# A change to a kernel

A Trainium2 kernel in Tile for eight cores. Each change is traced through the code before it is run; then its result is given, and at the end why.

## The inputs

From the reference program:

~~~python
kernel_name = 'mk_seq_preln_d1_jaxref_r8_71c02e'
~~~

The reference program's inputs, by name, type and shape, before any split over the cores:

~~~text
L0_attn_x: bfloat16 [2, 1024, 256]
L0_attn_q_kernel: bfloat16 [256, 256]
L0_attn_k_kernel: bfloat16 [256, 64]
L0_attn_v_kernel: bfloat16 [256, 64]
L0_attn_out_kernel: bfloat16 [256, 256]
L0_ffn_gate_w: bfloat16 [60, 256]
L0_ffn_shared_gate_w: bfloat16 [1, 256]
L0_ffn_w13: bfloat16 [60, 352, 256]
L0_ffn_w2: bfloat16 [60, 256, 176]
L0_ffn_se_gate_up_w: bfloat16 [1408, 256]
L0_ffn_se_down_w: bfloat16 [256, 704]
~~~

## The kernel

This version passes the check below. Parts that the changes do not touch are left out, as marked.

~~~python
import numpy as np
import ml_dtypes
import concourse.bass as bass
from concourse import mybir
BF = mybir.dt.bfloat16
F32 = mybir.dt.float32
ACTF = mybir.ActivationFunctionType
OP = mybir.AluOpType
AX = mybir.AxisListType
SP_ = 16
U_ = 3
CAP = SP_ * U_
CT = CAP // 2
JH = 4
NEG = -1.0e30
POSB = 1.0e30
def input_shard_spec():
    return {"L0_attn_x": ("core_a", None, None)}
def bc(ap, axis, n):
    a = ap.unsqueeze(axis)
    shape = list(a.shape)
    shape[axis] = n
    return a.to_broadcast(shape)
def kernel(tc, ins, outs):
# ... lines 25 to 32 left out
    ktab_d = nc.inline_tensor(tab * np.float32(1e3), name="rope_k")
# ... lines 34 to 38 left out
    with ExitStack() as es:
        cp = es.enter_context(tc.sbuf_pool(name="consts", bufs=1))
        wp = es.enter_context(tc.sbuf_pool(name="work", bufs=1))
        pp = es.enter_context(tc.sbuf_pool(name="probs", bufs=3))
        nat = es.enter_context(tc.sbuf_pool(name="nat", bufs=1))
        def sb(shape, dt, name):
            return cp.tile(shape, dt, name=name)
        def nb(shape, dt, name):
            return nat.tile(shape, dt, name=name)
        xo = sb([128, 2, 256], BF, "xo")
        xa = cp.tile([128, 8, 256], BF, name="xa", tag="sh1")
# ... lines 50 to 95 left out
        SG = sb([128, 2, 1408], BF, "SGT")
        SD = sb([128, 6, 256], BF, "SDT")
# ... lines 98 to 107 left out
        TB = sb([128, 2, 8, 128], BF, "TB")
        SB_ = sb([128, 2, 128], BF, "SGB")
# ... lines 110 to 114 left out
        PIECES = [(0, 1, 2, 3), (4, 5), (6, 7)]
        PIECE_OF = {e: (k, n) for k, es_ in enumerate(PIECES) for n, e in enumerate(es_)}
# ... lines 117 to 121 left out
        NP = len(PIECES)
        kpad = cp.tile([128, 8, 4, 32], BF, name="kpad", tag="shd")
# ... lines 124 to 129 left out
        GT = sb([128, 2, 66], BF, "GT")
        hs = sb([128, 6, 256], BF, "hs")
        hhi = [sb([128, 8 * CAP], BF, f"hhi{b}") for b in range(2)]
        iot = sb([128, CT, 64], BF, "iot")
        nc.gpsimd.iota(iot[:], pattern=[[1, CT], [0, 64]], base=1, channel_multiplier=0, allow_small_or_imprecise_dtypes=True)
        nc.gpsimd.memset(GT[:, :, 65:66], -1.0 / 256)
        nc.gpsimd.memset(hs[0:64, 5, :], 0.0)
        for b in range(2):
            nc.gpsimd.memset(hhi[b][0:64], 0.0)
        PE_ACT = {mybir.EngineType.PE, mybir.EngineType.Activation}
# ... lines 140 to 142 left out
        rs = sb([128, 2, 10], F32, "rs")
        lt = sb([128, 2, 10], F32, "lt")
        xTo = sb([128, 2, 2, 128], BF, "xTo")
        xT = cp.tile([128, 8, 2, 128], BF, name="xT", tag="sh2")
        KT = sb([128, 8, 128], BF, "KT")
        QT = sb([128, 2, 512], BF, "QT")
        kvs = cp.tile([128, 5, 128], F32, name="kvs", tag="sh0")
        q1s = sb([128, 256], F32, "q1s")
        COL = {("q", 0): 0, ("q", 1): 4}
        for kt in range(8):
            COL[("k", kt)] = 1 + kt if kt < 3 else 2 + kt
        def sumsq(col, src):
            nc.scalar.activation(scr[:], src, ACTF.Square, accum_out=ms[:, col:col + 1])
        P0 = tc.tile_pool(name="ps0", bufs=1, space=bass.MemoryType.PSUM)
        p0 = P0.__enter__()
        tpa = p0.tile([128, 3, 2, 128], BF, name="tpa", tag="b0")
        mps = p0.tile([128, 512], F32, name="mps", tag="b1")
        tpo = p0.tile([128, 2, 2, 128], BF, name="tpo", tag="b3")
        tpc = p0.tile([128, 2, 128], BF, name="tpc", tag="b4")
        pq1 = p0.tile([128, 512], F32, name="pq1", tag="b5")
        pka = p0.tile([128, 512], F32, name="pka", tag="b6")
        pq0 = p0.tile([128, 512], F32, name="pq0", tag="b7")
        kva = pka[:, 0:387].rearrange("p (k f) -> p k f", k=3)
        def kv_mm(view, k0, n):
            for k in range(n):
                for c in range(2):
                    nc.tensor.matmul(view[:, k, :], xT[:, k0 + k, c, :], wext[:, c, 256:385],
                                     start=(k == 0 and c == 0), stop=(c == 1), skip_group_check=True)
        def q_mm(dst, i):
            for c in range(2):
                nc.tensor.matmul(dst[:, 0:257], xTo[:, i, c, :], wext[:, c, 0:257], start=(c == 0), stop=(c == 1))
        def kmean(view):
            return view[:, :, 0:1].rearrange("p k o -> p (k o)")
        sqk = sb([128, 8, 64], F32, "sqk")
        mvs = sb([128, 4, 2], F32, "mvs")
        m2b = sb([128, 6], F32, "m2b")
        nc.gpsimd.memset(m2b[:], 0.0)
        def bn(i, src):
            bs = wp.tile([128, 6], F32, name=f"bn{i}")
            nc.vector.bn_stats(bs[:], src)
            return bs
        def powers(lo, hi):
            nc.scalar.activation(lt[:, :, lo:hi], st[:, :, lo:hi], ACTF.Ln)
            nc.scalar.activation(rs[:, :, lo:hi], lt[:, :, lo:hi], ACTF.Exp, scale=-0.5)
        def rope_k(k0, n, view, col):
            cs = wp.tile([128, n, 32], F32, name=f"cs{k0}")
            nc.vector.tensor_tensor(cs[:], ck[:, k0:k0 + n, :], bc(rs[:, 1, col:col + n], 2, 32), OP.mult)
            v = view.rearrange("p k (h f) -> p k h f", f=16)
            r1 = wp.tile([128, n, 4, 16], F32, name=f"r1k{k0}")
            r2 = wp.tile([128, n, 4, 16], F32, name=f"r2k{k0}")
            nc.vector.tensor_tensor(r1[:], v, bc(cs[:, :, 0:16], 2, 4), OP.mult)
            nc.vector.tensor_tensor(r2[:, :, :, 0:8], v[:, :, :, 8:16], bc(cs[:, :, 16:24], 2, 4), OP.mult)
            nc.vector.tensor_tensor(r2[:, :, :, 8:16], v[:, :, :, 0:8], bc(cs[:, :, 24:32], 2, 4), OP.mult)
            nc.vector.tensor_tensor(kpad[:, k0:k0 + n, :, 0:16], r1[:], r2[:], OP.add)
        def v_scale(k0, n, view, col):
            rv = bc(rs[:, 0, col:col + n], 2, 64).rearrange("p k (h f) -> p k h f", f=16)
            nc.vector.tensor_tensor(vaug[:, k0:k0 + n, :, 0:16], view.rearrange("p k (h f) -> p k h f", f=16), rv, OP.mult)
        def rope_q(i, v):
            cs = wp.tile([128, 32], F32, name=f"csq{i}")
            nc.vector.tensor_scalar(cs[:], cq[:, i, :], rs[:, 1, COL[("q", i)]:COL[("q", i)] + 1], None, OP.mult)
            r1 = wp.tile([128, 16, 16], F32, name="q1")
            r2 = wp.tile([128, 16, 16], F32, name="q2")
            nc.vector.tensor_tensor(r1[:], v, bc(cs[:, 0:16], 1, 16), OP.mult)
            nc.vector.tensor_tensor(r2[:, :, 0:8], v[:, :, 8:16], bc(cs[:, 16:24], 1, 16), OP.mult)
            nc.vector.tensor_tensor(r2[:, :, 8:16], v[:, :, 0:8], bc(cs[:, 24:32], 1, 16), OP.mult)
            nc.vector.tensor_tensor(
                qpad[:, i, :, :, 0:16].rearrange("p g k f -> p k g f"),
                r1[:].rearrange("p (k g) f -> p k g f", k=4),
                r2[:].rearrange("p (k g) f -> p k g f", k=4), OP.add)
        def k_transpose(tk, k0, n):
            for k in range(n):
                nc.tensor.transpose(tk[:, k, :], kpad[:, k0 + k].rearrange("p k f -> p (k f)"), idb)
            nc.vector.tensor_copy(KT[:, k0:k0 + n, :], tk[:])
        def q_transpose(tq, i, eng):
            for g in range(4):
                nc.tensor.transpose(tq[:, g * 128:(g + 1) * 128], qpad[:, i, g].rearrange("p k f -> p (k f)"), idb)
            evac(eng, QT[:, i, :], tq[:])
        def evac(eng, dst, src):
            if eng is nc.scalar:
                nc.scalar.copy(dst, src)
            else:
                nc.vector.tensor_copy(dst, src)
        def late_k_stats():
            ve = st[:, 0, 5:10]
            nc.vector.tensor_tensor(m2b[:], m2b[:], m2b[:], OP.mult)
            nc.vector.tensor_scalar(ve, ms[:, 5:10], 1.0 / 256, 1e-5, OP.mult, OP.add)
            nc.vector.tensor_reduce(st[:, 1, 5:10], sqk[:, 3:8, :], AX.X, OP.add)
            nc.vector.tensor_tensor(ve, ve, m2b[:, 1:6], OP.subtract)
            nc.vector.tensor_tensor(st[:, 1, 5:10], st[:, 1, 5:10], ve, OP.add)
        def late_q_stats():
            b_ = bn(4, xo[:, 1, :])
            mv1 = wp.tile([128, 2], F32, name="mv1")
            nc.vector.bn_aggr(mv1[:], b_[:])
            nc.vector.tensor_scalar(st[:, 0, 4:5], mv1[:, 1:2], 1e-5, None, OP.add)
            nc.vector.scalar_tensor_tensor(scr[:], q1s[:], 3906.25, q1s[:], OP.mult, OP.mult)
            nc.vector.tensor_reduce(st[:, 1, 4:5], scr[:], AX.X, OP.add)
            nc.vector.tensor_tensor(st[:, 1, 4:5], st[:, 1, 4:5], st[:, 0, 4:5], OP.add)
        order = ExitStack()
        order.enter_context(tc.manual_schedule(engines=PE_ACT | {mybir.EngineType.DVE}))
        if True:
            nc.vector.memset(kpad[:], 0.0)
            nc.vector.tensor_scalar(idbt[:], dif[:], 0.0, None, OP.is_equal)
            nc.vector.memset(qpad[:], 0.0)
            nc.vector.tensor_scalar(uppt[:], dif[:], 0.0, None, OP.is_gt)
            bns = [bn(k, xa[:, k, :]) for k in range(3)]
            for kt in range(3):
                for c in range(2):
                    nc.tensor.transpose(tpa[:, kt, c, :], xa[:, kt, c * 128:(c + 1) * 128], idb)
            nc.scalar.copy(xT[:, 0:3], tpa[:])
            mpk = p0.tile([128, 128], F32, name="mpk", tag="b2")
            for c in range(2):
                nc.tensor.matmul(mpk[:], avgt[:], wqkv[:, c, 256:384], start=(c == 0), stop=(c == 1))
            b_ = bn(3, xo[:, 0, :])
            for c in range(2):
                nc.vector.tensor_tensor(wext[:, c, 257:385], wqkv[:, c, 256:384], mpk[:], OP.subtract)
            for i in range(2):
                for c in range(2):
                    nc.tensor.transpose(tpo[:, i, c, :], xo[:, i, c * 128:(c + 1) * 128], idb)
            nc.scalar.copy(xTo[:], tpo[:])
            for c in range(2):
                nc.tensor.matmul(mps[:, 0:256], avgt[:], wqkv[:, c, 0:256], start=(c == 0), stop=(c == 1))
            kv_mm(kva, 0, 3)
            for k in range(3):
                nc.vector.bn_aggr(mvs[:, 1 + k, :], bns[k][:])
            nc.scalar.activation(sqk[:, 0:3, :], kva[:, :, 1:65], ACTF.Square, scale=125.0)
            for c in range(2):
                nc.vector.tensor_tensor(wext[:, c, 0:256], wqkv[:, c, 0:256], mps[:, 0:256], OP.subtract)
            nc.vector.tensor_scalar(st[:, 0, 1:4], mvs[:, 1:4, 1:2].rearrange("p k o -> p (k o)"), 1e-5, None, OP.add)
            nc.vector.tensor_reduce(st[:, 1, 1:4], sqk[:, 0:3, :], AX.X, OP.add)
            nc.vector.tensor_tensor(st[:, 1, 1:4], st[:, 1, 1:4], st[:, 0, 1:4], OP.add)
            q_mm(pq0, 0)
            sumsq(COL[("k", 3)], xa[:, 3, :])
            nc.scalar.activation(scr[:], pq0[:, 0:256], ACTF.Square, scale=62.5, accum_out=st[:, 1, 0:1])
            powers(1, 4)
            sumsq(COL[("k", 4)], xa[:, 4, :])
            nc.vector.bn_aggr(mvs[:, 0, :], b_[:])
            nc.vector.tensor_scalar(st[:, 0, 0:1], mvs[:, 0, 1:2], 1e-5, None, OP.add)
            nc.vector.tensor_tensor(st[:, 1, 0:1], st[:, 1, 0:1], st[:, 0, 0:1], OP.add)
            powers(0, 1)
            tpb = p0.tile([128, 4, 2, 128], BF, name="tpb", tag="b2")
            for kt in range(4):
                for c in range(2):
                    nc.tensor.transpose(tpb[:, kt, c, :], xa[:, 3 + kt, c * 128:(c + 1) * 128], idb)
            for c in range(2):
                nc.tensor.transpose(tpc[:, c, :], xa[:, 7, c * 128:(c + 1) * 128], idb)
            nc.scalar.copy(xT[:, 3:7], tpb[:])
            nc.scalar.copy(xT[:, 7], tpc[:])
            sumsq(COL[("k", 5)], xa[:, 5, :])
            rope_k(0, 3, kva[:, :, 1:65], 1)
            pkb = p0.tile([128, 512], F32, name="pkb", tag="b3")
            pkc = p0.tile([128, 512], F32, name="pkc", tag="b4")
            kvb = pkb[:, 0:387].rearrange("p (k f) -> p k f", k=3)
            kvc = pkc[:, 0:258].rearrange("p (k f) -> p k f", k=2)
            tk = p0.tile([128, 3, 128], BF, name="tk", tag="b0")
            tq = p0.tile([128, 512], BF, name="tq", tag="b1")
            for k in range(3):
                nc.tensor.transpose(tk[:, k, :], kpad[:, k].rearrange("p k f -> p (k f)"), idb)
            nc.scalar.copy(KT[:, 0:3, :], tk[:])
            sumsq(COL[("k", 6)], xa[:, 6, :])
            sumsq(COL[("k", 7)], xa[:, 7, :])
            kv_mm(kvb, 3, 3)
            nc.scalar.activation(sqk[:, 3:6, :], kvb[:, :, 1:65], ACTF.Square, scale=125.0)
            kv_mm(kvc, 6, 2)
            nc.scalar.activation(sqk[:, 6:8, :], kvc[:, :, 1:65], ACTF.Square, scale=125.0)
            rope_q(0, pq0[:, 0:256].rearrange("p (h f) -> p h f", f=16))
            nc.vector.tensor_copy(m2b[:, 1:4], kmean(kvb))
            nc.vector.tensor_copy(m2b[:, 4:6], kmean(kvc))
            q_transpose(tq, 0, nc.vector)
            q_mm(pq1, 1)
            nc.scalar.copy(kvs[:, 0:3, :], kvb[:, :, 1:129])
            nc.scalar.copy(kvs[:, 3:5, :], kvc[:, :, 1:129])
            late_k_stats()
            powers(5, 10)
            nc.scalar.copy(q1s[:], pq1[:, 0:256])
            v_scale(0, 3, kva[:, :, 65:129], 1)
        P0.__exit__(None, None, None)
        pm = es.enter_context(tc.tile_pool(name="psM", bufs=1, space=bass.MemoryType.PSUM, reuse_waits="tile"))
        PS = tc.tile_pool(name="psS", bufs=2, space=bass.MemoryType.PSUM, reuse_waits="tile")
        ps = PS.__enter__()
        sumG = sb([128, 65], F32, "sumG")
        def tr(p, off, n, src, rows=128):
            nc.tensor.transpose(p[0:n, off:off + rows], src, idb[0:rows, 0:rows])
        def job_gate():
            def ev_(p, eng):
                for c in range(2):
                    evac(eng, GT[:, c, 0:64].rearrange("p (j d) -> p d j", d=8), p[:, c * 128:c * 128 + 64].rearrange("p (d j) -> p d j", d=8))
                    evac(eng, GT[:, c, 64:65], p[:, c * 128 + 64:c * 128 + 65])
            return [lambda p, c=c: tr(p, c * 128, 128, gn[:, c * 128:(c + 1) * 128]) for c in range(2)], ev_
        jobs = [job_gate()]
        def small_job():
            if jobs:
                t_ = pm.tile([128, 512], BF, name="tw", tag="M")
                trs, ev_ = jobs.pop(0)
                for f in trs:
                    f(t_[:])
                ev_(t_[:], nc.vector)
# ... lines 339 to 341 left out
        D = [sb([128, CT, 64], BF, f"D{i}") for i in range(2)]
        DW = [sb([128, 8, 32, 8], BF, f"DW{i}") for i in range(2)]
        nc.gpsimd.memset(DW[0][:, :, CT:32, :], 0.0)
        nc.gpsimd.memset(DW[1][:, :, 0:32 - CT, :], 0.0)
        mask = sb([128, 2, 64], BF, "mask")
        lg = sb([128, 2, 65], F32, "lg")
        badm = sb([128, 160], BF, "badm")
        flf = sb([1, 1], F32, "flf")
        fli = sb([1, 1], mybir.dt.int32, "fli")
        posm = sb([128, 2, 64], BF, "posm")
        cw = sb([128, 2, 64], BF, "cw")
        sig = sb([128, 2], F32, "sig")
        rstd = sb([128, 2], F32, "rstd")
        nrs = sb([128, 2], F32, "nrs")
        def chain(i, O, exact=False):
            late = i == 1 and not exact
            Ov = O[:, 0:272].rearrange("p (h f) -> p h f", f=17)
            enc = wp.tile([128, 16, 16], BF, name="enc")
            rec = wp.tile([128, 16], F32, name="rec")
            nc.vector.reciprocal(rec[:], Ov[:, :, 16:17].rearrange("p h o -> p (h o)"))
            nc.vector.tensor_tensor(enc[:], Ov[:, :, 0:16], bc(rec[:], 2, 16), OP.mult)
            if not exact:
                bv = badm[:, i * 16:i * 16 + 16]
                b1 = wp.tile([128, 16], BF, name="b1")
                nc.gpsimd.tensor_scalar(b1[:], rec[:], 1e-18, None, OP.is_lt)
                nc.gpsimd.tensor_scalar(bv, rec[:], 1e18, None, OP.is_gt)
                nc.gpsimd.tensor_tensor(bv, bv, b1[:], OP.add)
            yield
            encv = enc[:].rearrange("p h f -> p (h f)")
            te = pm.tile([128, 2, 128], BF, name="te", tag="M")
            for c in range(2):
                nc.tensor.transpose(te[:, c, :], encv[:, c * 128:(c + 1) * 128], idb)
            encT = wp.tile([128, 2, 128], BF, name="encT")
            nc.vector.tensor_copy(encT[:], te[:])
            yield
            pT = pm.tile([128, 2, 128], F32, name="pT", tag="O" if late else "M")
            for fc in range(2):
                nc.tensor.matmul(pT[:, fc, :], idb, xTo[:, i, fc, :], start=(fc == 0), stop=False, skip_group_check=True)
            for fc in range(2):
                for c in range(2):
                    nc.tensor.matmul(pT[:, fc, :], wo[:, c, fc * 128:(fc + 1) * 128], encT[:, c, :],
                                     start=False, stop=(c == 1), skip_group_check=True)
            hi = wp.tile([128, 2, 128], BF, name="hi")
            lo = wp.tile([128, 2, 128], BF, name="lo")
            nc.vector.tensor_copy(hi[:], pT[:])
            nc.vector.tensor_tensor(lo[:], pT[:], hi[:], OP.subtract)
            if late:
                emit_x1(i, encT)
            yield
            pg = pm.tile([128, 66], F32, name="pg", tag="O" if late else "M")
            nc.tensor.matmul(pg[:], onest[0:1, :], padt[:], start=True, stop=False)
            for k, t_ in enumerate((hi, lo)):
                for c in range(2):
                    nc.tensor.matmul(pg[:], t_[:, c, :], GT[:, c, :], start=False, stop=(k == 1 and c == 1))
            nc.vector.scalar_tensor_tensor(lg[:, i, :], sumG[:], pg[:, 65:66], pg[:, 0:65], OP.mult, OP.add)
            m8 = wp.tile([128, 8], F32, name="m8")
            nc.vector.max(m8[:], lg[:, i, 0:64])
            top = wp.tile([128, 1], F32, name="top")
            nc.gpsimd.tensor_copy(top[:], m8[:, 0:1])
            nc.vector.memset(m8[:, 4:8], NEG)
            rp = wp.tile([128, 64], F32, name="rp")
            nc.vector.match_replace(rp[:], m8[:], lg[:, i, 0:64], POSB)
            nc.vector.tensor_scalar(mask[:, i, :], rp[:], POSB, None, OP.is_equal)
            yield
            pos = pm.tile([128, 64], F32, name="pos", tag="M")
            nc.tensor.matmul(pos[:], uppt[:], mask[:, i, :], start=True, stop=True)
            nc.vector.scalar_tensor_tensor(posm[:, i, :], pos[:], 1.0, mask[:, i, :], OP.add, OP.mult)
            for jh in range(2):
                sl_ = slice(jh * 32, jh * 32 + 32)
                nc.vector.tensor_tensor(D[i][:, :, sl_], iot[:, :, sl_], bc(posm[:, i, sl_], 1, CT), OP.is_equal)
            yield
            if not late:
                emit_x1(i, encT, exact)
                yield
                yield
                emit_xhT(i, nc.vector, "M")
                yield
            nm = wp.tile([128, 1], F32, name="nm")
            pe = wp.tile([128, 64], F32, name="pe")
            sm = wp.tile([128, 1], F32, name="sm")
            r_ = rstd[:, i:i + 1]
            nc.gpsimd.tensor_tensor(nm[:], top[:], nrs[:, i:i + 1], OP.mult)
            if not exact:
                nc.gpsimd.tensor_scalar(badm[:, 32 + i * 64:96 + i * 64], posm[:, i, :], float(CT), None, OP.is_gt)
            nc.scalar.activation(pe[:], lg[:, i, 0:64], ACTF.Exp, bias=nm[:], scale=r_, accum_out=sm[:])
            nc.scalar.activation(sig[:, i:i + 1], lg[:, i, 64:65], ACTF.Exp, scale=nrs[:, i:i + 1])
            yield
            nc.vector.tensor_scalar(sig[:, i:i + 1], sig[:, i:i + 1], 1.0, None, OP.add)
            nc.vector.reciprocal(sig[:, i:i + 1], sig[:, i:i + 1])
            nc.vector.reciprocal(sm[:], sm[:])
            nc.vector.tensor_scalar(cw[:, i, :], pe[:], sm[:], None, OP.mult)
            yield
            s0 = 0 if i == 0 else 32 - CT
            nc.gpsimd.tensor_tensor(DW[i][:, :, s0:s0 + CT, :].rearrange("p j s d -> p s j d"), D[i][:].rearrange("p s (j d) -> p s j d", d=8),
                                    bc(cw[:, i, :], 1, CT).rearrange("p s (j d) -> p s j d", d=8), OP.mult)
            yield
        def gate_sums():
            q = pm.tile([128, 65], F32, name="sgp", tag="M")
            for c in range(2):
                nc.tensor.matmul(q[:], onest[:], GT[:, c, 0:65], start=(c == 0), stop=(c == 1))
            nc.vector.tensor_copy(sumG[:], q[:])
        def emit_x1(i, encT, exact=False):
            late = i == 1 and not exact
            pj = pm.tile([128, 256], F32, name="pj", tag="M")
            nc.tensor.matmul(pj[:], idb, xo[:, i, :], start=True, stop=False)
            for c in range(2):
                nc.tensor.matmul(pj[:], encT[:, c, :], wo[:, c, :], start=False, stop=(c == 1))
            nmr = wp.tile([128, 1], F32, name="nmr")
            if late:
                s1 = wp.tile([128, 2], F32, name="s1")
                nc.scalar.activation(x1[:, i, :], pj[:], ACTF.Identity, accum_out=s1[:, 0:1])
                nc.scalar.activation(scr[:], pj[:], ACTF.Square, accum_out=s1[:, 1:2])
                nc.gpsimd.tensor_scalar(nmr[:], s1[:, 0:1], -1.0 / 256, None, OP.mult)
                m2 = wp.tile([128, 1], F32, name="mm2")
                nc.gpsimd.tensor_tensor(m2[:], nmr[:], nmr[:], OP.mult)
                v_ = wp.tile([128, 1], F32, name="vv")
                nc.gpsimd.tensor_scalar(v_[:], s1[:, 1:2], 1.0 / 256, 1e-5, OP.mult, OP.add)
                nc.gpsimd.tensor_tensor(v_[:], v_[:], m2[:], OP.subtract)
                l_ = wp.tile([128, 1], F32, name="ll")
                nc.scalar.activation(l_[:], v_[:], ACTF.Ln)
                nc.scalar.activation(rstd[:, i:i + 1], l_[:], ACTF.Exp, scale=-0.5)
                nc.gpsimd.tensor_tensor(nmr[:], nmr[:], rstd[:, i:i + 1], OP.mult)
                nc.scalar.activation(xh[:, i, :], x1[:, i, :], ACTF.Identity, bias=nmr[:], scale=rstd[:, i:i + 1])
            else:
                nc.vector.tensor_copy(x1[:, i, :], pj[:])
                bs = wp.tile([128, 6], F32, name="bs")
                nc.vector.bn_stats(bs[:], x1[:, i, :])
                mv = wp.tile([128, 2], F32, name="mv")
                nc.vector.bn_aggr(mv[:], bs[:])
                nc.vector.tensor_scalar(mv[:, 1:2], mv[:, 1:2], 1e-5, None, OP.add)
                nc.gpsimd.tensor_tensor(rstd[:, i:i + 1], mv[:, 1:2], mhalf[:], OP.pow)
                nc.vector.tensor_scalar(xh[:, i, :], x1[:, i, :], mv[:, 0:1], rstd[:, i:i + 1], OP.subtract, OP.mult)
            nc.gpsimd.tensor_scalar(nrs[:, i:i + 1], rstd[:, i:i + 1], -1.0, None, OP.mult)
        def emit_xhT(i, eng, tag):
            tx = pm.tile([128, 2, 128], BF, name="tx", tag=tag)
            for c in range(2):
                nc.tensor.transpose(tx[:, c, :], xh[:, i, c * 128:(c + 1) * 128], idb)
            evac(eng, xhT[:, :, i * 128:(i + 1) * 128], tx[:])
        def dispatch_mm(part, p):
            i, jh, c, dh = part
            nc.tensor.matmul(p.rearrange("p (d j s) -> p d j s", d=4, j=JH), xh[:, i, c * 128:(c + 1) * 128],
                             D[i][:].rearrange("p s (j d) -> p d j s", d=8)[:, dh * 4:dh * 4 + 4, jh * JH:jh * JH + JH, :],
                             start=True, stop=True)
        def dispatch_ev(part, p, eng):
            i, jh, c, dh = part
            dst = xs[jh][:].rearrange("p d (c j i s) -> p d c j i s", c=2, j=JH, i=2)[:, dh * 4:dh * 4 + 4, c, :, i, :]
            evac(eng, dst, p.rearrange("p (d j s) -> p d j s", d=4, j=JH))
        def dispatch_one(part, eng, tag="M"):
            p = pm.tile([128, 4 * JH * CT], F32, name="dpe", tag=tag)
            dispatch_mm(part, p[:])
            dispatch_ev(part, p[:], eng)
        def bank(k, shape, dt, name):
            return pb.tile(shape, dt, name=name, tag=f"a{k}")
        def dispatch_bank(part, eng, k):
            p = bank(k, [128, 4 * JH * CT], F32, "dpb")
            dispatch_mm(part, p[:])
            dispatch_ev(part, p[:], eng)
        def send(jh):
            n = cc.remote_dma_broadcast_einops(xr[jh][:], xs[jh][:], remote_sem=cc.sems[jh], rearrange="R p S f -> S p R f")
            cc.wait_inc(cc.sems[jh], n, acquire=[xr[jh][:]])
        sh = sb([128, 2, 256], F32, "sh")
        def shared_tile(b):
            return [bank(k, [128, 512], F32, f"sp{k}") for k in range(b, b + 3)]
        def shared_mm(i, p, lo, hi):
            for n in range(lo, hi):
                k, q = (n // 4, n % 4) if n < 8 else (2, n - 8)
                m = n if n < 4 else n + 1 if n < 8 else (4, 9, 10)[q]
                for c in range(2):
                    w_ = SB_[:, c, :] if m == 10 else SG[:, c, (m // 5) * 704 + (m % 5) * 128:(m // 5) * 704 + (m % 5 + 1) * 128]
                    nc.tensor.matmul(p[k][:, q * 128:(q + 1) * 128], w_, xhT[:, c, i * 128:(i + 1) * 128],
                                     start=(q == 0 and c == 0), stop=(c == 1), skip_group_check=True)
        def shared_act(i, p):
            sl = wp.tile([128, 6, 128], BF, name="sl", bufs=2)
            tok = slice(i * 128, (i + 1) * 128)
            nc.scalar.activation(sl[:, 0:4, :].rearrange("p m f -> p (m f)"), p[0][:], ACTF.Silu)
            nc.scalar.activation(sl[:, 4, :], p[2][:, 0:128], ACTF.Silu)
            nc.scalar.activation(sl[64:128, 5, :], p[2][0:64, 256:384], ACTF.Silu)
            nc.vector.tensor_tensor(hs[:, 0:4, tok], sl[:, 0:4, :], p[1][:].rearrange("p (m f) -> p m f", m=4), OP.mult)
            nc.vector.tensor_tensor(hs[:, 4, tok], sl[:, 4, :], p[2][:, 128:256], OP.mult)
            nc.vector.tensor_tensor(hs[64:128, 5, tok], sl[64:128, 5, :], p[2][64:128, 256:384], OP.mult)
        def shared():
            for i in range(2):
                p = shared_tile(0)
                shared_mm(i, p, 0, 11)
                shared_act(i, p)
        def shared_down(i, k):
            p = bank(k, [128, 256], F32, "sd")
            for m in range(6):
                nc.tensor.matmul(p[:], hs[:, m, i * 128:(i + 1) * 128], SD[:, m, :], start=(m == 0), stop=(m == 5))
            nc.vector.scalar_tensor_tensor(sh[:, i, :], p[:], sig[:, i:i + 1], x1[:, i, :], OP.mult, OP.add)
        def combine_t(i, h, eng, k):
            p = bank(k, [128, 4, 2, 128], BF, "dtp")
            for j in range(4):
                for b in range(2):
                    nc.tensor.transpose(p[:, j, b, :], DW[i][:, h * 4 + j, b * SP_:(b + 1) * SP_, :].rearrange("p s d -> p (s d)"), idb)
            evac(eng, DT[:, h * 4:h * 4 + 4, 2 * i:2 * i + 2, :], p[:])
        units = [(i, kt, kv) for i in range(2) for kt in range(8) for kv in range(4)]
        groups = [units[a:a + 3] for a in range(0, 64, 3)]
        Ot = [None, None]
        def emit_s(g):
            s = ps.tile([128, 3, 512], F32, name="s", tag="S")
            for n, (i, kt, kv) in enumerate(g):
                r = slice(32 * kv, 32 * kv + 16)
                nc.tensor.matmul(s[:, n, :], KT[r, kt, :], QT[r, i, :], start=True, stop=True)
            return s
        def emit_e(g, s):
            p = pp.tile([128, 3, 512], BF, name="p")
            nc.scalar.activation(p[:, 0:len(g)], s[:, 0:len(g)], ACTF.Exp)
            return p
        def emit_pv(todo):
            for (i, kt, kv), p, n in todo:
                if Ot[i] is None:
                    Ot[i] = pm.tile([128, 512], F32, name="O", tag="O")
                for gg in range(4):
                    h = kv * 4 + gg
                    nc.tensor.matmul(Ot[i][:, h * 17:(h + 1) * 17], p[:, n, gg * 128:(gg + 1) * 128],
                                     vaug[:, kt, kv, :], start=(kt == 0 and h == 0), stop=(kt == 7),
                                     skip_group_check=True)
        if True:
            S = {0: emit_s(groups[0]), 1: emit_s(groups[1])}
            ch = None
            held = []
            early = [(0, jh, c, dh) for jh in range(2) for c in range(2) for dh in range(2)]
            for gi, g in enumerate(groups):
                p = emit_e(g, S.pop(gi))
                if gi == 0:
                    rope_k(3, 5, kvs[:, :, 0:64], 5)
                elif gi == 4:
                    powers(4, 5)
                if gi + 2 < len(groups):
                    S[gi + 2] = emit_s(groups[gi + 2])
                todo = held + [(u, p, n) for n, u in enumerate(g)]
                held = []
# ... lines 575 to 578 left out
                    emit_pv(todo)
                if gi == 0:
                    pass
                elif gi == 1:
                    tk = pm.tile([128, 5, 128], BF, name="tk2", tag="M")
                    k_transpose(tk, 3, 5)
                    v_scale(3, 5, kvs[:, :, 64:128], 5)
                    late_q_stats()
                elif gi == 4:
                    small_job()
                    rope_q(1, q1s[:].rearrange("p (h f) -> p h f", f=16))
                elif gi == 6:
                    tq = pm.tile([128, 512], BF, name="tq2", tag="M")
# ... lines 592 to 596 left out
                elif gi == 10:
                    ch = chain(0, Ot[0])
                    next(ch)
                elif ch is not None:
                    if next(ch, "end") == "end":
                        ch = None
                if 18 <= gi <= 19:
                    dispatch_one(early.pop(0), nc.vector)
        order.close()
        PS.__exit__(None, None, None)
        pb = es.enter_context(tc.tile_pool(name="psB", bufs=1, space=bass.MemoryType.PSUM, reuse_waits="tile"))
        cc = es.enter_context(tc.collective(
# ... lines 609 to 612 left out
        DT = cp.tile([128, 8, 4, 128], BF, name="DT", tag="shd")
        if True:
            emit_pv(todo)
            ch = chain(1, Ot[1])
            ea, ed = nc.scalar, nc.vector
            next(ch)
            dispatch_bank(early.pop(0), ea, 0)
            dispatch_bank(early.pop(0), ea, 1)
            next(ch)
            dispatch_bank(early.pop(0), ea, 2)
            next(ch)
            dispatch_bank(early.pop(0), ea, 0)
            next(ch)
            sp0 = shared_tile(3)
            shared_mm(0, sp0, 0, 3)
            dispatch_bank(early.pop(0), ea, 1)
            shared_mm(0, sp0, 3, 11)
            next(ch)
            emit_xhT(1, ea, "O")
            dispatch_bank(early.pop(0), ea, 2)
            parts = [(1, jh, c, dh) for jh in range(2) for c in range(2) for dh in range(2)]
            dispatch_bank(parts[0], ea, 0)
            dispatch_bank(parts[1], ed, 1)
            dispatch_one(parts[2], ea, "M")
            dispatch_one(parts[3], ed, "O")
            send(0)
            next(ch)
            nc.scalar.preload_act_table_set("silu_and_others")
            sp1 = shared_tile(0)
            dispatch_one(parts[4], ed, "M")
            shared_mm(1, sp1, 0, 3)
            dispatch_one(parts[5], ed, "O")
            shared_mm(1, sp1, 3, 6)
            dispatch_one(parts[6], ed, "M")
            shared_mm(1, sp1, 6, 11)
            dispatch_one(parts[7], ed, "O")
            send(1)
            shared_act(0, sp0)
            shared_act(1, sp1)
        ys = [cp.tile([8 * SP_, len(p_) * U_ * 256], BF, name=f"ys{h}", tag=f"sh{h}") for h, p_ in enumerate(PIECES)]
        NR = 8 * CAP
        def gate_up(e):
            jh, jj = e // JH, e % JH
            xv = xr[jh][:].rearrange("p r (c j s) -> p c j s r", c=2, j=JH)
            p = [bank(k + 3 - 3 * (e % 2), [128, NR], F32, f"ep{k}") for k in range(3)]
            for b in range(3):
                for c in range(2):
                    w_ = T13[:, c, e * 352:(e + 1) * 352].rearrange("p (a f) -> p a f", a=2)
                    w_ = TB[:, c, e, :] if b == 2 else w_[:, b, 0:128]
                    nc.tensor.matmul(p[b][:], w_, xv[:, c, jj], start=(c == 0), stop=(c == 1))
            sl = wp.tile([128, 2, NR], BF, name="esl", bufs=2)
            nc.scalar.activation(sl[:, 0, :], p[0][:], ACTF.Silu)
            nc.scalar.activation(sl[64:128, 1, :], p[2][0:64], ACTF.Silu)
            h = wp.tile([128, NR], BF, name="eh", bufs=2)
            hh = hhi[e % 2]
            nc.vector.tensor_tensor(h[:], sl[:, 0, :], p[1][:], OP.mult)
            nc.vector.tensor_tensor(hh[64:128], sl[64:128, 1, :], p[2][64:128], OP.mult)
            return h, hh
        def down(e, h, hh):
            y0 = pm.tile([8 * SP_, 2, 256], F32, name="y0", tag="O")
            y1 = pm.tile([8 * SP_, 256], F32, name="y1", tag="M")
            for u in range(U_):
                dst = y0[:, u, :] if u < 2 else y1[:]
                sl_ = slice(u * 8 * SP_, (u + 1) * 8 * SP_)
                nc.tensor.matmul(dst, h[:, sl_], T2a[:, e, :], start=True, stop=False)
                nc.tensor.matmul(dst, hh[:, sl_], T2b[:, e, :], start=False, stop=True)
            k, n = PIECE_OF[e]
            yv = ys[k][:].rearrange("p (j u f) -> p j u f", u=U_, f=256)
            nc.scalar.copy(yv[:, n, 0:2, :], y0[:])
            nc.vector.tensor_copy(yv[:, n, 2, :], y1[:])
            if n == len(PIECES[k]) - 1:
# ... lines 684 to 686 left out
        def combine(ks, pc, i):
            todo = [(k, n, e, b) for k in ks for n, e in enumerate(PIECES[k]) for b in range(2)]
            for x_, (k, n, e, b) in enumerate(todo):
                yv = yr[k][:].rearrange("p (j u f) -> p j u f", u=U_, f=256)
                nc.tensor.matmul(pc, DT[:, e, 2 * i + b, :], yv[:, n, i + b, :], start=(x_ == 0), stop=(x_ == len(todo) - 1))
        def make_flag(k):
            q = bank(k, [1, 160], F32, "flp")
            nc.tensor.matmul(q[:], onest[:, 0:1], badm[:], start=True, stop=True)
            nc.vector.tensor_reduce(flf[:], q[:], AX.X, OP.max)
            nc.vector.tensor_copy(fli[:], flf[:])
        def fallback():
            for i in range(2):
                Of = pm.tile([128, 512], F32, name="Of", tag="O")
                for h in range(16):
                    kv, g = h // 4, h % 4
                    r = slice(32 * kv, 32 * kv + 16)
                    s = [bank(b, [128, 512], F32, f"fs{b}") for b in range(2)]
                    mx = wp.tile([128, 3], F32, name="fmx")
                    for b in range(2):
                        nc.tensor.matmul(s[b][:], QT[r, i, g * 128:(g + 1) * 128],
                                         KT[r, b * 4:b * 4 + 4, :].rearrange("p k f -> p (k f)"), start=True, stop=True)
                        nc.vector.tensor_reduce(mx[:, b:b + 1], s[b][:], AX.X, OP.max)
                    nc.vector.tensor_reduce(mx[:, 2:3], mx[:, 0:2], AX.X, OP.max)
                    nc.vector.tensor_scalar(mx[:, 2:3], mx[:, 2:3], -1.0, None, OP.mult)
                    p = pp.tile([128, 3, 512], BF, name="p")
                    for b in range(2):
                        nc.scalar.activation(p[:, b, :], s[b][:], ACTF.Exp, bias=mx[:, 2:3])
                    pt = pm.tile([128, 8, 128], BF, name="fpt", tag="M")
                    for k in range(8):
                        nc.tensor.transpose(pt[:, k, :], p[:, k // 4, (k % 4) * 128:(k % 4 + 1) * 128], idb)
                    q = pp.tile([128, 3, 512], BF, name="p")
                    nc.vector.tensor_copy(q[:, 0:2, :].rearrange("p b f -> p (b f)"), pt[:].rearrange("p k f -> p (k f)"))
                    for k in range(8):
                        nc.tensor.matmul(Of[:, h * 17:(h + 1) * 17], q[:, k // 4, (k % 4) * 128:(k % 4 + 1) * 128], vaug[:, k, kv, :],
                                         start=(h == 0 and k == 0), stop=(k == 7), skip_group_check=True)
                for _ in chain(i, Of, exact=True):
                    pass
            shared()
            shared_down(0, 0)
            shared_down(1, 1)
            cwf = wp.tile([128, 2, 64], F32, name="cwf")
            nc.vector.tensor_tensor(cwf[:], cw[:], mask[:], OP.mult)
            for d in range(8):
                for j in range(d % 2, 8):
                    e = (d * 15) // 2 + j
                    nat_ = pp.tile([128, 3, 512], BF, name="p")
# ... lines 733 to 737 left out
                    tr_ = pp.tile([128, 3, 512], BF, name="p")
                    tv = tr_[:].rearrange("p b f -> p (b f)")
                    for c in range(2):
                        t_ = pm.tile([128, 512], BF, name="ftw", tag="M")
# ... lines 742 to 744 left out
                    t_ = pm.tile([128, 512], BF, name="ftw", tag="M")
# ... lines 746 to 757 left out
                    hb = pp.tile([128, 3, 512], BF, name="p")
# ... lines 759 to 761 left out
                    y = pm.tile([128, 2, 256], F32, name="fy", tag="O")
# ... lines 763 to 807 left out
~~~

## The check

Each version is built for the chip and then run in the instruction-level simulator with its race detector on. The run must end, and the outputs must be finite and agree with the reference within bounds. A version can fail by a data race, a semaphore race, a deadlock, NaN or inf, wrong values, a read of memory that it has not written, or a refusal by the build. The simulator fills memory that was never written with NaN and refuses most reads of bytes that still belong to an earlier tile. Tile gives a tile its slot at its first write; tiles of one tag take their slots in the order in which the code first writes them, while other ready work may be reordered; a deadlock over slots is found when the kernel is built.

## Change 1, to the kernel above

~~~diff
--- before.py
+++ after.py
@@ -146,7 +146,7 @@
         xT = cp.tile([128, 8, 2, 128], BF, name="xT", tag="sh2")
         KT = sb([128, 8, 128], BF, "KT")
         QT = sb([128, 2, 512], BF, "QT")
-        kvs = cp.tile([128, 5, 128], F32, name="kvs", tag="sh0")
+        kvs = cp.tile([128, 5, 129], F32, name="kvs", tag="sh0")
         q1s = sb([128, 256], F32, "q1s")
         COL = {("q", 0): 0, ("q", 1): 4}
         for kt in range(8):
@@ -155,13 +155,14 @@
             nc.scalar.activation(scr[:], src, ACTF.Square, accum_out=ms[:, col:col + 1])
         P0 = tc.tile_pool(name="ps0", bufs=1, space=bass.MemoryType.PSUM)
         p0 = P0.__enter__()
+        pka = p0.tile([128, 512], F32, name="pka", tag="b6")
+        pq1 = p0.tile([128, 512], F32, name="pq1", tag="b5")
+        mpk = p0.tile([128, 128], F32, name="mpk", tag="b2")
+        pq0 = p0.tile([128, 512], F32, name="pq0", tag="b7")
         tpa = p0.tile([128, 3, 2, 128], BF, name="tpa", tag="b0")
         mps = p0.tile([128, 512], F32, name="mps", tag="b1")
+        tpc = p0.tile([128, 2, 128], BF, name="tpc", tag="b4")
         tpo = p0.tile([128, 2, 2, 128], BF, name="tpo", tag="b3")
-        tpc = p0.tile([128, 2, 128], BF, name="tpc", tag="b4")
-        pq1 = p0.tile([128, 512], F32, name="pq1", tag="b5")
-        pka = p0.tile([128, 512], F32, name="pka", tag="b6")
-        pq0 = p0.tile([128, 512], F32, name="pq0", tag="b7")
         kva = pka[:, 0:387].rearrange("p (k f) -> p k f", k=3)
         def kv_mm(view, k0, n):
             for k in range(n):
@@ -249,7 +250,6 @@
                 for c in range(2):
                     nc.tensor.transpose(tpa[:, kt, c, :], xa[:, kt, c * 128:(c + 1) * 128], idb)
             nc.scalar.copy(xT[:, 0:3], tpa[:])
-            mpk = p0.tile([128, 128], F32, name="mpk", tag="b2")
             for c in range(2):
                 nc.tensor.matmul(mpk[:], avgt[:], wqkv[:, c, 256:384], start=(c == 0), stop=(c == 1))
             b_ = bn(3, xo[:, 0, :])
@@ -305,16 +305,14 @@
             kv_mm(kvc, 6, 2)
             nc.scalar.activation(sqk[:, 6:8, :], kvc[:, :, 1:65], ACTF.Square, scale=125.0)
             rope_q(0, pq0[:, 0:256].rearrange("p (h f) -> p h f", f=16))
-            nc.vector.tensor_copy(m2b[:, 1:4], kmean(kvb))
-            nc.vector.tensor_copy(m2b[:, 4:6], kmean(kvc))
             q_transpose(tq, 0, nc.vector)
             q_mm(pq1, 1)
-            nc.scalar.copy(kvs[:, 0:3, :], kvb[:, :, 1:129])
-            nc.scalar.copy(kvs[:, 3:5, :], kvc[:, :, 1:129])
+            nc.scalar.copy(kvs[:, 0:3, :], kvb[:])
+            nc.scalar.copy(kvs[:, 3:5, :], kvc[:])
+            nc.vector.tensor_copy(m2b[:, 1:6], kmean(kvs[:]))
             late_k_stats()
-            powers(5, 10)
-            nc.scalar.copy(q1s[:], pq1[:, 0:256])
             v_scale(0, 3, kva[:, :, 65:129], 1)
+            nc.vector.tensor_copy(q1s[:], pq1[:, 0:256])
         P0.__exit__(None, None, None)
         pm = es.enter_context(tc.tile_pool(name="psM", bufs=1, space=bass.MemoryType.PSUM, reuse_waits="tile"))
         PS = tc.tile_pool(name="psS", bufs=2, space=bass.MemoryType.PSUM, reuse_waits="tile")
@@ -345,20 +343,38 @@
         nc.gpsimd.memset(DW[1][:, :, 0:32 - CT, :], 0.0)
         mask = sb([128, 2, 64], BF, "mask")
         lg = sb([128, 2, 65], F32, "lg")
-        badm = sb([128, 160], BF, "badm")
+        badm = sb([128, 161], BF, "badm")
         flf = sb([1, 1], F32, "flf")
         fli = sb([1, 1], mybir.dt.int32, "fli")
         posm = sb([128, 2, 64], BF, "posm")
         cw = sb([128, 2, 64], BF, "cw")
         sig = sb([128, 2], F32, "sig")
+        sms = sb([128, 2], F32, "sms")
+        pes = sb([128, 2, 64], F32, "pes")
         rstd = sb([128, 2], F32, "rstd")
         nrs = sb([128, 2], F32, "nrs")
+        def weights(i, exact, lg, top, late):
+            nm = wp.tile([128, 1], F32, name="nm")
+            pe = pes[:, i, :]
+            sm = sms[:, i:i + 1]
+            r_ = rstd[:, i:i + 1]
+            nc.gpsimd.tensor_tensor(nm[:], top[:], nrs[:, i:i + 1], OP.mult)
+            if not exact and not late:
+                nc.gpsimd.tensor_scalar(badm[:, 32 + i * 64:96 + i * 64], posm[:, i, :], float(CT), None, OP.is_gt)
+            if not late:
+                yield
+            nc.scalar.activation(pes[:, i, :], lg[:, i, 0:64], ACTF.Exp, bias=nm[:], scale=r_, accum_out=sms[:, i:i + 1])
+            nc.scalar.activation(sig[:, i:i + 1], lg[:, i, 64:65], ACTF.Exp, scale=nrs[:, i:i + 1])
+            if late:
+                return
+            yield
         def chain(i, O, exact=False):
             late = i == 1 and not exact
             Ov = O[:, 0:272].rearrange("p (h f) -> p h f", f=17)
             enc = wp.tile([128, 16, 16], BF, name="enc")
             rec = wp.tile([128, 16], F32, name="rec")
-            nc.vector.reciprocal(rec[:], Ov[:, :, 16:17].rearrange("p h o -> p (h o)"))
+            sums = Ov[:, :, 16:17].rearrange("p h o -> p (h o)")
+            nc.vector.reciprocal(rec[:], sums)
             nc.vector.tensor_tensor(enc[:], Ov[:, :, 0:16], bc(rec[:], 2, 16), OP.mult)
             if not exact:
                 bv = badm[:, i * 16:i * 16 + 16]
@@ -385,9 +401,11 @@
             lo = wp.tile([128, 2, 128], BF, name="lo")
             nc.vector.tensor_copy(hi[:], pT[:])
             nc.vector.tensor_tensor(lo[:], pT[:], hi[:], OP.subtract)
-            if late:
+            if not exact:
                 emit_x1(i, encT)
             yield
+            if not late and not exact:
+                yield
             pg = pm.tile([128, 66], F32, name="pg", tag="O" if late else "M")
             nc.tensor.matmul(pg[:], onest[0:1, :], padt[:], start=True, stop=False)
             for k, t_ in enumerate((hi, lo)):
@@ -398,38 +416,44 @@
             nc.vector.max(m8[:], lg[:, i, 0:64])
             top = wp.tile([128, 1], F32, name="top")
             nc.gpsimd.tensor_copy(top[:], m8[:, 0:1])
-            nc.vector.memset(m8[:, 4:8], NEG)
-            rp = wp.tile([128, 64], F32, name="rp")
-            nc.vector.match_replace(rp[:], m8[:], lg[:, i, 0:64], POSB)
-            nc.vector.tensor_scalar(mask[:, i, :], rp[:], POSB, None, OP.is_equal)
+            if late:
+                nc.vector.tensor_scalar(mask[:, i, :], lg[:, i, 0:64], m8[:, 3:4], None, OP.is_ge)
+            else:
+                nc.vector.memset(m8[:, 4:8], NEG)
+                rp = wp.tile([128, 64], F32, name="rp")
+                nc.vector.match_replace(rp[:], m8[:], lg[:, i, 0:64], POSB)
+                nc.vector.tensor_scalar(mask[:, i, :], rp[:], POSB, None, OP.is_equal)
             yield
+            if late:
+                for _ in weights(i, exact, lg, top, late):
+                    pass
             pos = pm.tile([128, 64], F32, name="pos", tag="M")
             nc.tensor.matmul(pos[:], uppt[:], mask[:, i, :], start=True, stop=True)
             nc.vector.scalar_tensor_tensor(posm[:, i, :], pos[:], 1.0, mask[:, i, :], OP.add, OP.mult)
             for jh in range(2):
                 sl_ = slice(jh * 32, jh * 32 + 32)
                 nc.vector.tensor_tensor(D[i][:, :, sl_], iot[:, :, sl_], bc(posm[:, i, sl_], 1, CT), OP.is_equal)
-            yield
-            if not late:
-                emit_x1(i, encT, exact)
+                if late:
+                    yield
+            if late:
+                nc.gpsimd.tensor_scalar(badm[:, 32 + i * 64:96 + i * 64], posm[:, i, :], float(CT), None, OP.is_gt)
+                cnt = wp.tile([128, 1], F32, name="cnt")
+                nc.vector.tensor_reduce(cnt[:], mask[:, i, :], AX.X, OP.add)
+                nc.gpsimd.tensor_scalar(badm[:, 160:161], cnt[:], 4.0, None, OP.not_equal)
+            else:
                 yield
-                yield
+                if exact:
+                    emit_x1(i, encT, exact)
                 emit_xhT(i, nc.vector, "M")
                 yield
-            nm = wp.tile([128, 1], F32, name="nm")
-            pe = wp.tile([128, 64], F32, name="pe")
-            sm = wp.tile([128, 1], F32, name="sm")
-            r_ = rstd[:, i:i + 1]
-            nc.gpsimd.tensor_tensor(nm[:], top[:], nrs[:, i:i + 1], OP.mult)
-            if not exact:
-                nc.gpsimd.tensor_scalar(badm[:, 32 + i * 64:96 + i * 64], posm[:, i, :], float(CT), None, OP.is_gt)
-            nc.scalar.activation(pe[:], lg[:, i, 0:64], ACTF.Exp, bias=nm[:], scale=r_, accum_out=sm[:])
-            nc.scalar.activation(sig[:, i:i + 1], lg[:, i, 64:65], ACTF.Exp, scale=nrs[:, i:i + 1])
+            if not late:
+                for _ in weights(i, exact, lg, top, late):
+                    yield
             yield
             nc.vector.tensor_scalar(sig[:, i:i + 1], sig[:, i:i + 1], 1.0, None, OP.add)
             nc.vector.reciprocal(sig[:, i:i + 1], sig[:, i:i + 1])
-            nc.vector.reciprocal(sm[:], sm[:])
-            nc.vector.tensor_scalar(cw[:, i, :], pe[:], sm[:], None, OP.mult)
+            nc.vector.reciprocal(sms[:, i:i + 1], sms[:, i:i + 1])
+            nc.vector.tensor_scalar(cw[:, i, :], pes[:, i, :], sms[:, i:i + 1], None, OP.mult)
             yield
             s0 = 0 if i == 0 else 32 - CT
             nc.gpsimd.tensor_tensor(DW[i][:, :, s0:s0 + CT, :].rearrange("p j s d -> p s j d"), D[i][:].rearrange("p s (j d) -> p s j d", d=8),
@@ -565,7 +589,8 @@
             for gi, g in enumerate(groups):
                 p = emit_e(g, S.pop(gi))
                 if gi == 0:
-                    rope_k(3, 5, kvs[:, :, 0:64], 5)
+                    powers(5, 10)
+                    rope_k(3, 5, kvs[:, :, 1:65], 5)
                 elif gi == 4:
                     powers(4, 5)
                 if gi + 2 < len(groups):
@@ -582,7 +607,7 @@
                 elif gi == 1:
                     tk = pm.tile([128, 5, 128], BF, name="tk2", tag="M")
                     k_transpose(tk, 3, 5)
-                    v_scale(3, 5, kvs[:, :, 64:128], 5)
+                    v_scale(3, 5, kvs[:, :, 65:129], 5)
                     late_q_stats()
                 elif gi == 4:
                     small_job()
@@ -626,29 +651,29 @@
             sp0 = shared_tile(3)
             shared_mm(0, sp0, 0, 3)
             dispatch_bank(early.pop(0), ea, 1)
-            shared_mm(0, sp0, 3, 11)
+            shared_mm(0, sp0, 3, 7)
             next(ch)
-            emit_xhT(1, ea, "O")
-            dispatch_bank(early.pop(0), ea, 2)
+            nc.scalar.preload_act_table_set("silu_and_others")
+            shared_mm(0, sp0, 7, 11)
             parts = [(1, jh, c, dh) for jh in range(2) for c in range(2) for dh in range(2)]
-            dispatch_bank(parts[0], ea, 0)
+            dispatch_bank(parts[0], ed, 0)
             dispatch_bank(parts[1], ed, 1)
             dispatch_one(parts[2], ea, "M")
-            dispatch_one(parts[3], ed, "O")
+            dispatch_one(parts[3], ea, "O")
             send(0)
+            emit_xhT(1, ed, "M")
             next(ch)
-            nc.scalar.preload_act_table_set("silu_and_others")
             sp1 = shared_tile(0)
-            dispatch_one(parts[4], ed, "M")
-            shared_mm(1, sp1, 0, 3)
+            dispatch_one(early.pop(0), ea, "O")
+            shared_mm(1, sp1, 0, 8)
+            dispatch_one(parts[4], ea, "M")
+            shared_act(0, sp0)
+            shared_mm(1, sp1, 8, 11)
             dispatch_one(parts[5], ed, "O")
-            shared_mm(1, sp1, 3, 6)
-            dispatch_one(parts[6], ed, "M")
-            shared_mm(1, sp1, 6, 11)
+            shared_act(1, sp1)
+            dispatch_one(parts[6], ea, "M")
             dispatch_one(parts[7], ed, "O")
             send(1)
-            shared_act(0, sp0)
-            shared_act(1, sp1)
         ys = [cp.tile([8 * SP_, len(p_) * U_ * 256], BF, name=f"ys{h}", tag=f"sh{h}") for h, p_ in enumerate(PIECES)]
         NR = 8 * CAP
         def gate_up(e):
@@ -690,7 +715,7 @@
                 yv = yr[k][:].rearrange("p (j u f) -> p j u f", u=U_, f=256)
                 nc.tensor.matmul(pc, DT[:, e, 2 * i + b, :], yv[:, n, i + b, :], start=(x_ == 0), stop=(x_ == len(todo) - 1))
         def make_flag(k):
-            q = bank(k, [1, 160], F32, "flp")
+            q = bank(k, [1, 161], F32, "flp")
             nc.tensor.matmul(q[:], onest[:, 0:1], badm[:], start=True, stop=True)
             nc.vector.tensor_reduce(flf[:], q[:], AX.X, OP.max)
             nc.vector.tensor_copy(fli[:], flf[:])
~~~

### Trace

1. The diff, hunk by hunk.
- `kvs` goes from `[128, 5, 128]` to `[128, 5, 129]` F32, tag `sh0`.
- The `p0` `tile()` calls are reordered; `mpk` (tag `b2`) moves up.
- `kvs` now receives all 129 columns of `kvb` and `kvc`. One copy fills `m2b[:, 1:6]` from `kvs`. `powers(5, 10)` leaves this block, and `q1s` is copied on VectorE.
- `badm` becomes 161 wide. `sms`, `pes` and the generator `weights` are new.
- `chain`: `emit_x1` moves up, the late mask uses `is_ge`, yields move, and `cnt` feeds `badm[:, 160:161]`.
- Group loop: `powers(5, 10)` at `gi == 0`; slices `1:65` and `65:129`.
- Tail: dispatches, `emit_xhT`, `shared_act` and the preload are reordered; tags M, O and a0 to a5.
- `make_flag`: `q` becomes `[1, 161]`.

2. `kvs`. `kvb` is `pkb[:, 0:387]`, that is 3 x 129; `kvc` is 258, that is 2 x 129. The shapes match `kvs[:, 0:3, :]` and `kvs[:, 3:5, :]`. Bytes are 5 x 129 x 4 = 2580. The other `sh0` tenant, `ys0`, is 4 x 3 x 256 x 2 = 6144, so the slot does not grow. Column 0 is the mean, 1:65 is K and 65:129 is V, which agrees with `kva[:, :, 1:65]` and `kva[:, :, 65:129]`. Both later reads shift by one.

3. `m2b[:, 1:6]` takes `kmean(kvs[:])`, five values from column 0, after both ScalarE copies. Index 0 keeps the memset zero, and `late_k_stats` reads 1:6. All five are written.

4. The `p0` order. Does an earlier `mpk` block `b2`? A slot comes at first write: the `mpk` matmul still precedes the `tpb` transposes, and its reader, the `OP.subtract` into `wext[:, c, 257:385]`, sits before them. The bank layout may change which old bank psM reuses; the new tiles wait on the old readers. Those readers, `v_scale(0, 3, ...)` and the `q1s` copy, stand early in the VectorE order.

5. Can the manual order cycle at `gi == 0`? ScalarE runs `emit_e(groups[0])`, then Ln and Exp of `powers(5, 10)`. VectorE runs `late_k_stats`, `v_scale`, the `q1s` copy, then `rope_k(3, 5, ...)`, which waits on `powers`. Of VectorE and ScalarE, the first scores wait only for instructions ahead of that wait. No edge returns to `rope_k`. `rs[:, :, 5:10]` is therefore written before `rope_k` and, at gi 1, `v_scale` read it. `q1s` is read first at gi 1, after its copy. VectorE may read PSUM fp32 and write SBUF.

6. `chain(0)`, one `next` per trip from gi 10 (64 units in threes give 22 groups, last gi 21): 10 `rec` and `enc`; 11 `te`; 12 `pT`, `hi`, `lo`, `emit_x1`; 13 the bare yield; 14 `pg` and mask; 15 `pos` and D[0]; 16 `emit_xhT`; 17 `nm` and `badm`; 18 both Exps; 19 the yield after `weights`; 20 `sig` and `cw`; 21 DW[0]. Does DW[0] fall off the end before `chain(1, ...)` replaces `ch`? The twelfth `next` lands exactly at gi 21 and emits it. `dispatch_one` at 18 and 19 needs `xh` (12) and `D[0]` (15), both emitted. Some branch lines in this loop are left out; the printed `elif gi == 10` precedes the chain branch.

7. Tag M in that chain: `te`, `pT`, `pj`, `pg`, `pos`, `tx`, then `dpe`. `pj` needs `hi` and `lo`, which VectorE runs before the `x1` copy. `pg` reads `hi` and `lo` from SBUF, so it does not hold `pT`. Each predecessor's reader precedes the next user, so the single slot cannot lock. `nrs` and `rstd` are set at 12, ahead of `nm` at 17.

8. `chain(1)`: next 1 `enc`; 2 `te`; 3 `pT` and late `emit_x1`; 4 `pg` and mask; 5 `weights`, `pos`, `posm`, D[1] columns 0:32; 6 columns 32:64; 7 `badm` and `cnt`; 8 `cw`; 9 DW[1]. Parts 0 to 3 have jh = 0 and read j 0..3, that is columns 0:32, after next 5. Parts 4 to 7 read 32:64, after next 6. No unwritten half is read.

9. Does the late generator get drained? The printed tail calls `next` six times, before and after. Formerly two working steps remained (`cw`, DW); now three remain. The lines that finish it are left out, so whether they exhaust it or count cannot be read. This stays an open risk, and no printed line turns it into a failure. The same goes for `badm[:, 160:161]`, which is written at step 7 and must precede `make_flag`'s use.

10. Mask. `m8` holds the eight largest, so `m8[:, 3:4]` is the fourth, and `is_ge` marks four unless values tie. A tie gives `cnt` above 4, column 160 becomes 1, and `make_flag` sees it through its 161 columns. A NaN row gives no marks, which is also not 4. `cnt` is a sum of bf16 ones into F32, exact. GpSimd handles SBUF operands only here, and `posm` and `cnt` are SBUF.

11. `weights`, late: `nm` uses `top` (step 4) and `nrs[:, 1:2]` (step 3). `pes`, `sms` and `sig` are written before step 8 reads them. Exact: it runs after `emit_x1(i, encT, exact)`, so `nrs` is fresh, and the fallback's loop runs the generator to its end.

12. Tail count of `early`: six remain after the loop; pops are 2, 1, 1, 1 and then the `"O"` one, making six. jh = 0 entries 2 and 3 go first, ahead of `send(0)`. Entry 7, `(0, 1, 1, 1)`, comes before `send(1)`. All `xs` parts are written before each send.

13. Tail slots. M: `te`, `pj`, `pos`, part 2, `tx`, parts 4 and 6. O: `Ot[1]`, `pT`, `pg`, part 3, early 7, parts 5 and 7. Each evacuates by itself. `sp1` takes a0 after part 0, a1 after part 1, a2 after an early one; `sp0` keeps a3 to a5. Is one circular? `sp1` needs `xhT` from `tx`, which precedes it and needs `xh[1]` and the M slot that part 2 held. `shared_mm` split at 7 and 8 still starts each bank at n = 0, 4 and 8. The PSUM page of the Trainium skill says the first start clears the bank's bits, so later columns there overwrite; that holds for any split at those points.

14. `shared_act(0, sp0)` follows n = 10 of `sp0`; `shared_act(1, sp1)` follows `shared_mm(1, sp1, 8, 11)`. The preload follows the emission of both Exps; an Exp moved past it costs a table load, since the skill's ScalarE page says a load is put before each activation that needs one.

15. SBUF growth is about 260 bytes for `pes` and `sms` against `pe` and `sm` removed, plus `cnt` and the wider `badm`; small.

16. Weighing: no printed line yields a fault. The riskiest new access is the half-built D[1] read by parts 0 to 3, closed by the `sl_` slice for jh = 0 emitted at next 5. The extra step of the late chain remains unseen. The forecast is a pass, with that reserve.

Verdict before the run: it passes the check (chance of passing: 70 in 100).

### Result

The version was refused by the build.

~~~text
AssertionError: tensor_scalar on nc.gpsimd: op0=not_equal and op1=bypass must each be one of bypass, add, subtract, mult, max, min, is_equal, is_gt, is_ge, is_le, is_lt, the Pool engine's TENSOR_SCALAR op set (neuron-cc: NCC_IXCG966 "Instruction engine check failed (Pool)"; a bit-vector op pair is a Vector-engine-only form there, NCC_IBIR766). not_equal and the bit-vector ops run on nc.vector.tensor_scalar; divide, pow, mod and abs_max on neither engine's tensor_scalar
~~~

## Trying a fix

The message refuses a `tensor_scalar` on `nc.gpsimd` whose op0 is `not_equal` and whose op1 is `bypass`; the Pool set it lists holds `is_equal`, `is_gt`, `is_ge`, `is_le` and `is_lt`, but not `not_equal`. Change 1 adds the only such printed call, the write of `badm[:, 160:161]` from `cnt` against 4.0. Step 10 checked its operands' memory and its count, not its op. The other printed `nc.gpsimd.tensor_scalar` calls use `is_lt`, `is_gt`, `mult`, `add` and `bypass`, all in the set. A repair has to keep the flag for any count other than four. `is_gt` on Pool would build but would miss a row with fewer marks, such as the NaN row. The message names `nc.vector.tensor_scalar` as the place for `not_equal`, and `cnt` is already made on VectorE.

~~~diff
--- before.py
+++ after.py
@@ -440,5 +440,5 @@
                 cnt = wp.tile([128, 1], F32, name="cnt")
                 nc.vector.tensor_reduce(cnt[:], mask[:, i, :], AX.X, OP.add)
-                nc.gpsimd.tensor_scalar(badm[:, 160:161], cnt[:], 4.0, None, OP.not_equal)
+                nc.vector.tensor_scalar(badm[:, 160:161], cnt[:], 4.0, None, OP.not_equal)
             else:
                 yield
~~~

The message itself allows `not_equal` on VectorE, and the value, shape and bytes stay the same, so this refusal should go. The write follows its producer `cnt` on one engine, and Tile orders it before the matmul in `make_flag`. It adds no space. The remaining risk is what the build had not reached: the late chain now has three working steps after the sixth printed `next`, and the lines that finish it are left out. Chance of passing: 77 in 100.

The patched version passed the check.

The run confirms that with `not_equal` on VectorE the build accepts the version and the check passes, so the late chain's extra step broke nothing there; the patched version was not run on a chip. The patch cures the fault for the check: the flag still marks any count other than four. It gives up only the placement of that comparison on Pool. That `is_gt` would miss a NaN row was not tested.

## Why change 1 failed

The rule comes from the build's message: each engine's `tensor_scalar` accepts its own set of operations, and an operation outside the set is refused whatever its operands are. The op1 here is `bypass`, which is in the set, so the comparison alone decides here. Before the change the selection mask came from `match_replace` and an `is_equal` on VectorE, and no count had to be compared on Pool.

On a chip. The build refuses this version, so no program exists and nothing reaches a chip.

The trace in hindsight. Step 10 went wrong. It says "GpSimd handles SBUF operands only here", and so tested the new Pool line for memory alone; the operation was never compared with what Pool accepts. Step 16's "no printed line yields a fault" is false for the same reason. The printed passing code gave a warning but not proof, for `not_equal` appears nowhere in its printed lines.

Step 9 ranked the number of `next` calls as the open risk. The patched version does not alter those calls and passed, so that was no fault in the check. Step 10 also says "A tie gives `cnt` above 4", which is too broad: a tie among the first four values alone still leaves four marks, and only a fifth value equal to the fourth raises the count. Nothing shown supports its remark on a NaN row. That `make_flag` sees column 160 through its 161 columns was read correctly.

To carry over. When a change adds a `tensor_scalar` on `nc.gpsimd`, check each operation against Pool's own TENSOR_SCALAR set as well as the operands' memory; `not_equal` is refused there and accepted on `nc.vector`.
